# A change to a kernel

A Trainium2 kernel in raw Bass. Each change is traced through the code before it is run; then its result is given, and at the end why.

## The kernel

This version passes the check below. Parts that the changes do not touch are left out, as marked.

~~~python
import numpy as np
import concourse.bass as bass
from concourse import mybir
F32 = mybir.dt.float32
I32 = mybir.dt.int32
BF16 = mybir.dt.bfloat16
F32R = mybir.dt.float32r
ALU = mybir.AluOpType
ACT = mybir.ActivationFunctionType
AX = mybir.AxisListType
N = 3125
E = 50000
D = 128
T = 125
NS = N // T
# ... lines 16 to 59 left out
def constants(g, o, c, ramp_i, ready):
# ... lines 61 to 63 left out
    g.memset(c["ident"][:, :], 0.0)
# ... lines 65 to 70 left out
    g.affine_select(out=c["ident"][:, :], in_=c["ident"][:, :], compare_op=ALU.not_equal,
                    fill=1.0, base=0, pattern=[[-1, 128]], channel_multiplier=1).then_inc(ready, 1)
GC = -(-NG // 128)
ROUND = 1.5 * 2 ** 23
EL = 128 - G
NXQ = -(-NS // 4)
# ... lines 77 to 88 left out
def edge_lanes(nc, c, d, x_src, x_dst, x_w, x, columns):
    from contextlib import ExitStack
    with ExitStack() as ctx:
# ... lines 92 to 96 left out
        before = c["h_t"][0:ER, 2 * EC:3 * EC].bitcast(I32)
# ... lines 98 to 120 left out
        xn = columns[0:T, 0, :, :].rearrange("p s c -> p (s c)")[:, 0:NS * D].rearrange("p (c f) -> p c f", f=D)
# ... lines 122 to 132 left out
        earlier = c["dinv_b"][:, 2560:2688]
# ... lines 134 to 143 left out
        p_t = pb("lanes_psum", [128, GC, 4, 128])
        p_f = p_t[:, :, :, :].rearrange("p k w e -> p k (w e)")
# ... lines 146 to 149 left out
        (s_ld, s_ls, s_lw, s_pad, s_el, s_st, s_lp, s_thr, s_self, s_mask, s_wp, s_v, s_bl, s_cn, s_sr, s_sz, s_ex, s_sm, s_of, s_sh, s_bg,
         s_lt, s_tab, s_p, s_lx, s_xt, s_xc, s_q, s_k) = (c["sems"].take("lanes_" + n) for n in names)
        s_gl = [c["sems"].take(f"lanes_gathered_{k}") for k in range(GC)]
        s_fix = c["sems"].take("lanes_made_local")
        block = ctx.enter_context(nc.Block(no_gpsimd_drain=True))
        @block.sync
        def _(sp):
            for r in SPREAD:
                sp.dma_start(ei[r, 1, :], x_dst.rearrange("(p c) -> p c", p=ER)[r, :]).then_inc(s_ld, 16)
            for r in SPREAD:
                sp.dma_start(ei[r, 0, :], x_src.rearrange("(p c) -> p c", p=ER)[r, :]).then_inc(s_ls, 16)
            sp.wait_ge(s_pad, 1)
            sp.dma_start(d["edges"][E:E + 128, :], pad[:, :]).then_inc(s_st, 16)
            sp.wait_ge(s_el, 1)
            sp.wait_ge(s_wp, 2)
            for r in SPREAD:
                sp.dma_start(d["edges"][0:E, :].rearrange("(p c) w -> p (c w)", p=ER)[r, :], el[r, :, :].rearrange("p c w -> p (c w)")).then_inc(s_st, 16)
        @block.scalar
        def _(act):
            last = (slice(0, ER - 1 - (ER - 1) % 16), slice(ER - 1 - (ER - 1) % 16, ER - 1))
            for r in last:
                act.dma_start(before[r.start + 1:r.stop + 1, :], x_dst.rearrange("(p c) -> p c", p=ER)[r, :]).then_inc(s_lp, 16)
            for r in SPREAD:
                act.dma_start(wi[r, :], x_w.rearrange("(p c) -> p c", p=ER)[r, :]).then_inc(s_lw, 16)
            act.wait_ge(s_ld, 32)
            act.wait_ge(s_ls, 32)
            act.wait_ge(s_lw, 32)
            for r in SPREAD:
                act.dma_start(xn[r, :, :].rearrange("p c f -> p (c f)"), x.rearrange("(p c) f -> p (c f)", p=T)[r, :]).then_inc(s_lx, 16)
            nc.scalar.copy(el[:, :, 2], wi[:, :]).then_inc(s_wp, 1)
            act.wait_ge(s_q, 1)
            nc.scalar.activation(el[:, :, 3], qf[:, 0, :], ACT.Copy, scale=float(G)).then_inc(s_wp, 1)
            for q in range(NXQ):
                n = min(4, NS - 4 * q)
                act.wait_ge(s_xt, q + 1)
                nc.scalar.copy(c["x_t"][:, :].rearrange("f (p c) -> f c p", c=NS)[:, 4 * q:4 * q + n, :], p_t[:, q % GC, 0:n, 0:T]).then_inc(s_xc, 1)
            for k in range(GC):
                act.wait_ge(s_lt, k + 1)
                nc.scalar.copy(c["lane_words"][:, :, k * 128:(k + 1) * 128], p_t[:, k, :, :]).then_inc(s_tab, 1)
        @block.gpsimd
        def _(pool):
            o = Order(pool, s_p)
            g = nc.gpsimd
            g.memset(before[0:1, :], -1)
            g.memset(step[:, EC:EC + 1], 1.0)
            g.iota(thr_i[:, 0:TURN], [[G, TURN]], base=HELD * GB * G, channel_multiplier=0)
            o.link(g.iota(thr_i[:, TURN:], [[G, 128 * GC - TURN]], base=0, channel_multiplier=0))
            g.tensor_copy(thr[:, :], thr_i[:, :]).then_inc(s_thr, 1)
            g.iota(node_i[:, :, :], [[0, GC], [1, G]], base=0, channel_multiplier=0)
            g.iota(own_i[:, :], [[128, GC]], base=0, channel_multiplier=1)
            g.memset(lanes[:, :, EL:128, 2:3], 1.0)
            o.link(g.iota(ind_i[:, :, :], [[128, GC], [-GB, NSP]], base=-GB, channel_multiplier=1))
            g.tensor_copy(node[:, 1, :, :], node_i[:, :, :])
            g.tensor_copy(lanes[:, :, EL:128, 1], node_i[:, :, :])
            g.tensor_copy(place[:, :], own_i[:, :]).then_inc(s_self, 1)
            g.memset(pad[:, :], 0.0)
            o.link(g.tensor_copy(ind[:, :, :], ind_i[:, :, :]))
            g.memset(pad[:, 1:2], -BIG).then_inc(s_pad, 1)
            constants(g, o, c, ramp_i, s_k)
            g.memset(nxt[:, :, :], 0.0)
            g.memset(prv[:, :, :], 0.0)
            g.memset(earlier[:, :], 1.0)
            g.memset(c["group_steps"][:, :, :], 1.0)
            o.link(g.tensor_scalar(inside[:, :, :], ind[:, :, :], 0.0, None, ALU.is_lt))
            for m, by in ((nxt, -1), (prv, 1)):
                g.affine_select(out=m[:, 0, :], in_=m[:, 0, :], compare_op=ALU.not_equal, fill=1.0, base=by, pattern=[[-1, 128]], channel_multiplier=1)
                g.affine_select(out=m[:, 1, :], in_=m[:, 1, :], compare_op=ALU.not_equal, fill=1.0, base=-127 * by, pattern=[[-1, 128]], channel_multiplier=1)
            g.affine_select(out=earlier[:, :], in_=earlier[:, :], compare_op=ALU.is_gt, fill=0.0, base=0, pattern=[[1, 128]], channel_multiplier=-1)
            k, at = TURN // 128, TURN % 128
            g.affine_select(out=c["group_steps"][:, k, :], in_=c["group_steps"][:, k, :], compare_op=ALU.not_equal, fill=1.0 - NSP * GB, base=-at, pattern=[[0, 128]],
                            channel_multiplier=1).then_inc(s_mask, 1)
            pool.wait_ge(s_sr, 1)
            pool.wait_ge(s_st, 48)
            for k in range(GC):
                pool.indirect_dma_start(lanes[:, k, 0:EL, :].rearrange("p e w -> p (e w)"), None, d["edges"][:, :],
                                        bass.IndirectOffsetOnAxis(ap=start_i[:, k:k + 1], axis=0)).then_inc(s_gl[k], 16)
        @block.tensor
        def _(pe):
            pe.wait_ge(s_bl, 2)
            for k in range(GC):
                nc.tensor.matmul(p_f[:, k, 0:EC + 1], below[:, k * 128:(k + 1) * 128], step[:, :], start=True, stop=True).then_inc(s_cn, 1)
            pe.wait_ge(s_k, 1)
            pe.wait_ge(s_mask, 1)
# ... lines 233 to 238 stand in the diff
                m = nc.tensor.matmul(p_s[:, 1, k:GC], c["ones"][:, :], extra[:, 0:GC - k], start=False, stop=k == GC - 1)
# ... lines 240 to 257 stand in the diff
                m.then_inc(s_lt, 1)
        @block.vector
        def _(dve):
            o = Order(dve, s_v)
            vec = nc.vector
            def split(whole, tile_i, tile, row, over, by):
                o.link(vec.tensor_scalar(tile_i, whole, 1.0 / by, 0.5 / by - 0.5, ALU.mult, ALU.add))
                o.link(vec.tensor_copy(tile, tile_i))
                o.link(vec.scalar_tensor_tensor(row, tile, -float(by), whole, ALU.mult, ALU.add))
                o.link(vec.tensor_scalar(over, row, float(by), None, ALU.is_ge))
                o.link(vec.tensor_tensor(tile, tile, over, ALU.add))
            dve.wait_ge(s_self, 1)
            o.link(vec.tensor_scalar(wraps[:, :], place[:, :], float(TURN), -float(NSP * GB), ALU.is_ge, ALU.mult))
            o.link(vec.scalar_tensor_tensor(group[:, :], place[:, :], float(HELD * GB), wraps[:, :], ALU.add, ALU.add))
            o.link(vec.tensor_scalar(own[:, 0, :], group[:, :], float(G), None, ALU.mult))
            vec.tensor_scalar(own[:, 1, :], group[:, :], float(NS * G), None, ALU.mult)
            o.link(vec.tensor_tensor(node[:, 0, :, :], node[:, 1, :, :], own[:, 0, :].unsqueeze(2).to_broadcast([128, GC, G]), ALU.add))
            split(node[:, 0, :, :], tile_i[:, :, :], tile[:, :, :], srow[:, :, :], sover[:, :, :], T)
            vec.scalar_tensor_tensor(lanes[:, :, EL:128, 0], sover[:, :, :], -float(T), srow[:, :, :], ALU.mult, ALU.add)
            vec.tensor_scalar(lanes[:, :, EL:128, 3], tile[:, :, :], float(G), None, ALU.mult)
            dve.wait_ge(s_thr, 1)
            dve.wait_ge(s_lp, 32)
            o.link(vec.tensor_copy(first[:, :], before[:, EC - 1:EC]))
            vec.tensor_scalar(below[:, :], thr[0:ER, :], first[:, 0:1], None, ALU.is_gt).then_inc(s_bl, 1)
            dve.wait_ge(s_ld, 32)
            vec.tensor_tensor(step[:, 0:EC], ei[:, 1, :], before[:, :], ALU.subtract).then_inc(s_bl, 1)
            dve.wait_ge(s_ls, 32)
            vec.tensor_scalar(qr[:, 0, :], ei[:, 0, :], 1.0 / T, 0.5 / T - 0.5, ALU.mult, ALU.add)
            o.link(vec.tensor_scalar(qr[:, 1, :], ei[:, 1, :], 1.0 / G, 0.5 / G - 0.5, ALU.mult, ALU.add))
            vec.tensor_scalar(qf[:, 0, :], qr[:, 0, :], ROUND, -ROUND, ALU.add, ALU.add).then_inc(s_q, 1)
            vec.tensor_scalar(qf[:, 1, :], qr[:, 1, :], ROUND, -ROUND, ALU.add, ALU.add).then_inc(s_q, 1)
            dve.wait_ge(s_q, 1)
            o.link(vec.scalar_tensor_tensor(cell_f[:, :], qf[:, 0, :], float(G), ei[:, 1, :], ALU.mult, ALU.add))
            vec.scalar_tensor_tensor(el[:, :, 0], qf[:, 0, :], -float(T), ei[:, 0, :], ALU.mult, ALU.add)
            dve.wait_ge(s_q, 2)
            vec.scalar_tensor_tensor(el[:, :, 1], qf[:, 1, :], float(NS * G - G), cell_f[:, :], ALU.mult, ALU.add).then_inc(s_el, 1)
            for k in range(GC):
                dve.wait_ge(s_cn, k + 1)
                o.link(vec.tensor_scalar(hits[:, :], p_f[:, k, 0:EC], own[:, 0, k:k + 1], 0.0, ALU.is_le, ALU.add, accum_out=cnt[:, k:k + 1]))
            o.link(vec.tensor_scalar(rowf[:, :], p_f[:, :, EC], -1.0, None, ALU.add))
            o.link(vec.scalar_tensor_tensor(start[:, :], rowf[:, :], float(EC), cnt[:, :], ALU.mult, ALU.add))
            vec.tensor_copy(start_i[:, :], start[:, :]).then_inc(s_sr, 1)
            dve.wait_ge(s_mask, 1)
            vec.tensor_scalar(ind[:, :, :], ind[:, :, :], -1.0, None, ALU.is_equal).then_inc(s_bg, 1)
            dve.wait_ge(s_bg, 1)
            vec.tensor_reduce(final[:, :], ind[:, :, :], AX.X, ALU.add).then_inc(s_bg, 1)
            dve.wait_ge(s_sz, 1)
            o.link(vec.tensor_tensor(size[:, :], p_s[:, 0, 0:GC], start[:, :], ALU.subtract))
            o.link(vec.tensor_scalar(left[:, :], size[:, :], -1.0, 0.0, ALU.add, ALU.max))
            split(left[:, :], more_i[:, :], more[:, :], size[:, :], left_over[:, :], EL)
            dve.wait_ge(s_bg, 2)
            vec.tensor_tensor(extra[:, :], more[:, :], final[:, :], ALU.add).then_inc(s_ex, 1)
            dve.wait_ge(s_sm, 1)
            vec.memset(c["extra_bounds"][0:1, 0:1], 0)
            vec.tensor_copy(c["extra_bounds"][0:1, 1:NSP + 1], p_s[0:1, 2, 0:NSP])
            o.link(vec.tensor_copy(base[:, :], p_s[:, 1, 0:GC]))
            vec.scalar_tensor_tensor(v[:, :], base[:, :], -float(EL), start[:, :], ALU.mult, ALU.add).then_inc(s_of, 1)
            dve.wait_ge(s_k, 1)
            for k in range(GC):
                i = vec.tensor_scalar(begun[:, k, :], c["ramp"][:, 0:UO], base[:, k:k + 1], None, ALU.is_ge)
            for k in range(GC):
                dve.wait_ge(s_gl[k], 16)
                vec.scalar_tensor_tensor(lanes[:, k, 0:EL, 1], lanes[:, k, 0:EL, 1], own[:, 1, k:k + 1], lanes[:, k, 0:EL, 3], ALU.subtract, ALU.subtract).then_inc(s_fix, 1)
            dve.wait_ge(s_of, 1)
            dve.wait_ge(s_sh, 1)
            vec.tensor_tensor(dv[:, :], v[:, :], p_s[:, 3, 0:GC], ALU.subtract)
def build_adjacency(nc, c, d, stage, ly):
    from contextlib import ExitStack
    with ExitStack() as ctx:
        def sb(name, shape, dt=F32):
            return ctx.enter_context(nc.sbuf_tensor(name, shape, dt))
        CELLS, RING, BANKS, EXTRA_AT = NS * G, 5, 5, 2
        CHUNK = 4
        SPREAD_AT, PLACED_AT, FIRST_AT, LISTED_AT, DEGREE_AT = 6, 13, 14, 21, 16
        EARLY = 4
        tab = c["lane_words"]
        ohr = c["dinv_b"][:, 0:RING * SUB * 128].rearrange("p (k q r) -> p k q r", k=RING, q=SUB)
        cell = c["h_t"][:, 0:RING * SUB * CELLS].rearrange("p (k q i) -> p k q i", k=RING, q=SUB)
        more = sb("extra_words", [128, 4])
        local = sb("extra_cell", [128, 1])
# ... lines 338 to 472 left out
        def _(pe):
# ... lines 474 to 511 left out
            nc.tensor.transpose(p_r, c["dinv_n"][:, :], c["ident"][0:T, 0:T]).then_inc(s_t, 1)
# ... lines 513 to 569 left out
def shared_tensors(nc):
    def sb(name, shape, dt=F32):
        return nc.alloc_sbuf_tensor(name, shape, dt)
    return {
# ... lines 574 to 576 left out
        "ones": sb("ones", [128, 128]), "ident": sb("ident", [128, 128]), "mean_w": sb("mean_w", [128, 128]), "center_w": sb("center_w", [128, 128]),
# ... lines 578 to 609 left out
class EdgePath:
# ... lines 611 to 620 left out
        self.after = sb("pairs_up_to_tile", [NS - 1, 1])
# ... lines 622 to 679 left out
    def tensor(self, pe, n):
# ... lines 681 to 699 left out
        if n == 7:
            pe.wait_ge(self.s_dl, 2)
            for a in range(4):
                m = nc.tensor.transpose(ps[0:KC, 1, a * 128:(a + 1) * 128], c["pair_dst"][:, a * KC:(a + 1) * KC], c["ident"][:, :])
# ... lines 704 to 710 left out
        if n == 9:
            pe.wait_ge(self.s_tc, 1)
            pe.wait_ge(self.s_bm, 2)
            for w in range(2):
                for a in range(4):
                    m = nc.tensor.transpose(turned[:, w, a, :], self.differs[:, w, a * KC:(a + 1) * KC], c["ident"][:, :])
            m.then_inc(self.s_bt, 1)
        if n == 11:
            pe.wait_ge(self.s_bs, 1)
            pe.wait_ge(self.s_ba, 8)
            for w, e in ((0, 127), (1, 0)):
                for a in range(4):
                    m = nc.tensor.matmul(turned[0:1, w, a, 0:KC], self.breaks[:, 2 + w, a, e:e + 1], c["ident"][0:KC, 0:KC], start=True, stop=True)
# ... lines 724 to 906 left out
class NodesNorm:
# ... lines 908 to 926 left out
    def tensor(self, pe, j):
# ... lines 928 to 930 left out
        for k, s in enumerate(READY[j]):
            i = self.nc.tensor.transpose(self.turned[j % 2][0:T, k * D:(k + 1) * D], self.c["x_t"][:, s * T:(s + 1) * T], self.c["ident"][:, :])
# ... lines 933 to 1086 left out
def gcn_layers(nc, c, d, ly, tail, path=None, branch=None, nodes=None, tables=None, head=None):
# ... lines 1088 to 1090 left out
    with ExitStack() as ctx:
# ... lines 1092 to 1151 left out
        def _(pe):
# ... lines 1153 to 1157 left out
            nc.tensor.transpose(vp[:, 0:nv * L], ly.rows[:, :], c["ident"][0:nv * L, 0:nv * L]).then_inc(s_vt, 1)
# ... lines 1159 to 1368 left out
def attention(nc, c, d, att, rows, acc, meanwhile):
    from contextlib import ExitStack
    with ExitStack() as ctx:
# ... lines 1372 to 1465 left out
        def _(pe):
            def terms(b):
# ... lines 1468 to 1472 left out
                for q in range(PQ):
                    o = p_z[:, b % 2, q * 128:(q + 1) * 128]
                    nc.tensor.matmul(o, xj[:, b % HOLD, q, :], c["ident"][:, :], start=True, stop=False, is_transpose=True)
# ... lines 1476 to 1488 left out
            def turn_scores(s):
# ... lines 1490 to 1492 left out
                nc.tensor.transpose(p_T, sc_e[:, :], c["ident"][:, :]).then_inc(s_T, 1)
            def turn_ends(s):
                pe.wait_ge(s_lt, s + 1)
                nc.tensor.matmul(p_r[:, 0:NL], lane_top[:, 127:128], c["ident"][0:NL, 0:NL], start=True, stop=True)
                nc.tensor.matmul(p_r[:, NL:2 * NL], lane_top[:, 0:1], c["ident"][0:NL, 0:NL], start=True, stop=True).then_inc(s_r, 1)
# ... lines 1498 to 1502 left out
            def weights(s):
# ... lines 1504 to 1510 left out
                nc.tensor.transpose(p_w[:, 0:NL], wt[:, :], c["ident"][0:NL, 0:NL]).then_inc(s_w, 1)
# ... lines 1512 to 1745 left out
def bridge_and_gate(nc, c, d, br, acc, rows, ea, w_f, w_s, ly, room):
    from contextlib import ExitStack
    with ExitStack() as ctx:
# ... lines 1749 to 1773 left out
        p_t = banks[:, 0, :].rearrange("f (k r) -> f k r", k=4)
# ... lines 1775 to 1850 left out
        def _(pe):
            def turn(g):
# ... lines 1853 to 1856 left out
                for k in range(n):
                    m = nc.tensor.transpose(p_t[:, k, 0:T], y[:, g % 2, k, :], c["ident"][0:T, 0:T])
# ... lines 1859 to 1889 left out
            def transposes(b):
# ... lines 1891 to 1893 left out
                for q in range(PQ):
                    m = nc.tensor.transpose(p_e[:, q * 128:(q + 1) * 128], e_n[:, b % 4, q, :], c["ident"][:, :])
# ... lines 1896 to 2007 left out
        def _(dve):
# ... lines 2009 to 2021 left out
            def added(g):
# ... lines 2023 to 2026 left out
                vec.scalar_tensor_tensor(t[:, g % 2, 0:n * T].rearrange("f (s r) -> f s r", r=T), p_t[:, 0:n, 0:T], br.att_bias[:, 0:1],
# ... lines 2028 to 2221 left out
~~~

## The check

Each version is built for the chip and then run in the instruction-level simulator with its race detector on. The run must end, and the outputs must be finite and agree with the reference within bounds. A version can fail by a data race, a semaphore race, a deadlock, NaN or inf, wrong values, a read of memory that it has not written, or a refusal by the build. The simulator fills memory that was never written with NaN and refuses most reads of bytes that still belong to an earlier tile.

## Change 1, to the kernel above

~~~diff
--- before.py
+++ after.py
@@ -233,6 +233,13 @@
             pe.wait_ge(s_sr, 1)
             nc.tensor.matmul(p_s[:, 0, 0:GC], nxt[:, 0, :], start[:, :], start=True, stop=False)
             nc.tensor.matmul(p_s[:, 0, 0:GC - 1], nxt[:, 1, :], start[:, 1:GC], start=False, stop=True).then_inc(s_sz, 1)
+            pe.wait_ge(s_lx, 32)
+            for s in range(NS):
+                if s % 4 == 0 and s // 4 >= GC:
+                    pe.wait_ge(s_xc, s // 4 - GC + 1)
+                t = nc.tensor.transpose(p_t[:, s // 4 % GC, s % 4, 0:T], xn[:, s, :], c["ident"][0:T, 0:T])
+                if s % 4 == 3 or s == NS - 1:
+                    t.then_inc(s_xt, 1)
             pe.wait_ge(s_ex, 1)
             nc.tensor.matmul(p_s[:, 1, 0:GC], earlier[:, :], extra[:, :], start=True, stop=False)
             for k in range(1, GC):
@@ -240,18 +247,11 @@
             for k in range(GC):
                 m = nc.tensor.matmul(p_s[0:1, 2, 0:NSP], extra[:, k:k + 1], inside[:, k, :], start=k == 0, stop=k == GC - 1)
             m.then_inc(s_sm, 1)
-            pe.wait_ge(s_lx, 32)
-            for s in range(NS):
-                if s % 4 == 0 and s // 4 >= GC:
-                    pe.wait_ge(s_xc, s // 4 - GC + 1)
-                t = nc.tensor.transpose(p_t[:, s // 4 % GC, s % 4, 0:T], xn[:, s, :], c["ident"][0:T, 0:T])
-                if s % 4 == 3 or s == NS - 1:
-                    t.then_inc(s_xt, 1)
             pe.wait_ge(s_of, 1)
             nc.tensor.matmul(p_s[:, 3, 0:GC], prv[:, 0, :], v[:, :], start=True, stop=False)
             nc.tensor.matmul(p_s[:, 3, 1:GC], prv[:, 1, :], v[:, 0:GC - 1], start=False, stop=True).then_inc(s_sh, 1)
-            pe.wait_ge(s_xc, NXQ)
             for k in range(GC):
+                pe.wait_ge(s_xc, k + (NXQ - 1 - k) // GC * GC + 1)
                 pe.wait_ge(s_fix, k + 1)
                 for w in range(4):
                     m = nc.tensor.transpose(p_t[:, k, w, :], lanes[:, k, :, w], c["ident"][:, :])
~~~

### Trace

1. The diff, hunk by hunk.
 - Hunk 1 inserts the x transposes on the tensor queue after the `s_sz` matmuls and before `pe.wait_ge(s_ex, 1)`. It touches `p_t` (GC banks of 4 x 128 fp32), `xn`, `ident`, and semaphores `s_lx`, `s_xc` and `s_xt`.
 - Hunk 2 removes the same block from after `m.then_inc(s_sm, 1)`.
 - Hunk 2 also drops `pe.wait_ge(s_xc, NXQ)` and puts `pe.wait_ge(s_xc, k + (NXQ - 1 - k) // GC * GC + 1)` inside the lane loop.

2. Are the counts in `p_t` still being read when the transposes overwrite them? `p_f` is a view of `p_t`, written by the `below` matmuls. VectorE reads it in the `hits` instructions and in `rowf` (column EC of every bank). `rowf` is linked, `start` is linked, and then `vec.tensor_copy(start_i...)` raises `s_sr`. PE passes `pe.wait_ge(s_sr, 1)` before the moved block, so every VectorE read of `p_f` is complete. That wait closes the question.

3. Are the operands ready? `ident` is built by `constants`, whose final select increments `s_k`, and PE waits for it earlier, beside `s_mask`. `xn` is loaded by the `SPREAD` DMAs, each adding 16 to `s_lx`. The other `SPREAD` loads are awaited at 32, so there are two pieces, and the moved `pe.wait_ge(s_lx, 32)` demands both. By the Trainium skill only the full increments mean that the data has landed, and 32 is the full total. No read of unwritten `xn` arises.

4. Can the earlier block form a cycle? NS = 25 and NXQ = 7, so `s_xt` is raised at s = 3, 7, 11, 15, 19, 23 and 24. PE needs `s_xc` from ScalarE when s // 4 >= GC. ScalarE first waits for `s_ld`, `s_ls`, `s_lw` and `s_q`. VectorE raises `s_q` before its count loop, without `s_ex`, `s_sz` or any x transpose. ScalarE then waits for `s_xt` q + 1 and raises `s_xc`. None of this needs `s_ex` or `s_sm`. VectorE, waiting for `s_sm`, is only delayed. No cycle is present.

5. The reuse inside the x block, taking GC = 5 as an example since NG is not printed. At s = 0 to 3 the bank is 0. At s = 12 it is 3. At s = 20 PE waits for `s_xc` >= 1, so copy 0 has left bank 0. At s = 24 it waits for 2, so copy 1 has left bank 1. This is correct.

6. Does the new lane wait cover the last x copy out of each bank? The last q with q % GC == k is k + ((6 - k) // GC) * GC, and its copy brings `s_xc` to q + 1.
 - GC = 5: k = 0 gives q = 5, wait 6; k = 1 gives q = 6, wait 7; k = 2, 3, 4 give 3, 4, 5.
 - GC = 4: the waits are 5, 6, 7, 4.
 - GC = 7: the waits are 1 to 7.
 For GC = 5 at k = 0, ScalarE may still run copy 6, which reads bank 1 while PE writes bank 0. The Trainium skill makes a collision a matter of the same bank and quadrant, so different banks are clean. At k = 1 the wait is 7. The falling thresholds afterwards are already met. `s_xc` is raised only by ScalarE's copies, in queue order, so no other increment can meet a wait.

7. Does the accumulator `p_s` change? Its matmuls keep their order: slot 0, `s_ex`, slots 1 and 2, `s_of`, slot 3. The `s_sz` group is closed with `stop=True` before the transposes. Its definition is left out. It must be apart from `p_t`, or the moved transposes could clear bits or collide with VectorE's read of `p_s[:, 0, 0:GC]` after `s_sz`. The old order gives evidence: slot 3 was written before `pe.wait_ge(s_xc, NXQ)`, while ScalarE could read any of the later `p_t` banks. Slot 0 is not carried across the block as an open group.

8. ScalarE now writes `c["x_t"]` before `s_ex` and `s_sm`. Could a scratch view lie there that VectorE or PE still reads, such as `extra`, `ind` or `nxt`? The printed views lie in `h_t`, `dinv_b` and `columns`. The remaining definitions are left out, so this is not shown either way. The `xn` reads themselves only end sooner.

9. Lane transposes: `pe.wait_ge(s_fix, k + 1)` still stands before each read of `lanes[:, k]`, and `m.then_inc(s_lt, 1)` still ends each k. ScalarE enters the `lane_words` loop only after all seven x copies, so its wait for `s_lt` comes later. PE needs nothing from those copies, so no cycle forms.

10. Weighing: no printed line yields a fault. The riskiest new access is the lane transpose into bank 0 while ScalarE may still copy another bank. The per-bank formula of `s_xc` closes it. The residual risk is an unseen overlap with `x_t` or `p_s`. The forecast is a pass.

Verdict before the run: it passes the check (chance of passing: 87 in 100).

### Result

The version passed the check.

## Why change 1 passed

A near version failed with a data race:

~~~text
PsumBankConflict: PSUM bank conflict (core 0): PE WRITE(lanes_psum) and the earlier Activation READ(lanes_psum) both use PSUM bank 1, partitions 0-31, and nothing orders them: the earlier instruction is Activation instruction #14 and engine PE is only synchronized with Activation instructions through #10.
Prior Instruction I-87 : ACT TensorCopy wait:S[lanes_x_turned]>=6 out=[dt.float32@x_t_set+20:[[3125, 128], [1, 4], [25, 125]]] in=[dt.float32@lanes_psum_set:[[2560, 128], [128, 4], [1, 125]]]  update:S[lanes_x_copied]++1
[cut]
~~~

From that version to this one:

~~~diff
--- before.py
+++ after.py
@@ -252,5 +252,5 @@
             nc.tensor.matmul(p_s[:, 3, 1:GC], prv[:, 1, :], v[:, 0:GC - 1], start=False, stop=True).then_inc(s_sh, 1)
             for k in range(GC):
-                pe.wait_ge(s_xc, NXQ - (NXQ - 1 - k) // GC * GC)
+                pe.wait_ge(s_xc, k + (NXQ - 1 - k) // GC * GC + 1)
                 pe.wait_ge(s_fix, k + 1)
                 for w in range(4):
~~~

The riskiest spot is the per-bank wait that replaces `pe.wait_ge(s_xc, NXQ)`. The message's `lanes_psum` row of 2560 elements over 4 x 128 gives GC = 5; NS = 25 gives NXQ = 7. ScalarE's copies q = 5 and q = 6 read banks 0 and 1 of `p_t` a second time, so PE must see `s_xc` reach 6 before bank 0 and 7 before bank 1. The new expression `k + (NXQ - 1 - k) // GC * GC + 1` gives 6, 7, 3, 4, 5.

The near version's `NXQ - (NXQ - 1 - k) // GC * GC` gives 2, 2, 7, 7, 7. At k = 0, PE starts after copy q = 1. The message names the copy waiting for `lanes_x_turned` >= 6, which is q = 5, with output offset 20 = 4 * 5 and `p_t` index 0 as input; "bank 1" is therefore likely the physical bank. Activation #14 against "through #10" is the same gap, q = 5 against q = 1.

The rule is in the message and the Trainium skill: two engines on one PSUM bank and quadrant need an ordering. Reads in other banks may overlap. The moved block is kept safe by `pe.wait_ge(s_sr, 1)`, since VectorE's reads of the counts come before `start_i`.

On a chip. No chip run of this version is shown, and a pass in the simulator leaves that open.

The trace in hindsight. The forecast was right. Step 6 decided it: its thresholds 6, 7, 3, 4, 5 for GC = 5 recount correctly, and the near version's message confirms that GC. Step 9 is false where, after naming "all seven x copies", it says "PE needs nothing from those copies": PE waits for their `s_xc`, up to 2 in the x block and up to 7 in the lane loop. No cycle follows, because PE raises all seven `s_xt` before the lane loop and needs only copies 0 and 1 inside the x block. Steps 7 and 8 rested on left-out definitions of `p_s` and the scratch views; the pass settles those overlaps for the simulator only. Step 2 also leans on the unprinted `Order`.

To carry over. When one wait for all copies out of a ring of PSUM banks becomes a wait per bank, compute for each bank the last copy that reads it and check that the threshold is that copy's index plus one, above all for banks used twice.
